# A change to a kernel

A Trainium2 kernel in raw Bass. Each change is traced through the code before it is run; then its result is given, and at the end why.

## The inputs

From the reference program:

~~~python
kernel_name = 'mk_decoder_postln_d1_seqx_r4_1db7b8'
~~~

The reference program's inputs, by name, type and shape:

~~~text
x: float32 [8, 512, 256]
ctx_1024: float32 [8, 512, 256]
L0_attn_Wq: float32 [256, 256]
L0_attn_Wkv: float32 [256, 512]
L0_attn_q_g: float32 [16]
L0_attn_q_b: float32 [16]
L0_attn_k_g: float32 [16]
L0_attn_k_b: float32 [16]
L0_attn_Wwin: float32 [256, 32]
L0_attn_bwin: float32 [32]
L0_attn_Wout: float32 [256, 256]
L0_ffn_router_w: float32 [8, 256]
L0_ffn_expert_w1: float32 [8, 1024, 256]
L0_ffn_expert_w2: float32 [8, 256, 1024]
~~~

## The kernel

This version passes the check below. Parts that the changes do not touch are left out, as marked.

~~~python
from contextlib import ExitStack
import concourse.bass as bass
from concourse import mybir
F32 = mybir.dt.float32
I32 = mybir.dt.int32
U32 = mybir.dt.uint32
BF16 = mybir.dt.bfloat16
F16 = mybir.dt.float16
ALU = mybir.AluOpType
ACT = mybir.ActivationFunctionType
AX = mybir.AxisListType
P = 128
B, L, E = 8, 512, 256
T = B * L
C = E // P
H, D = 16, 16
K = 17
R = K // 2
CHUNK = T // P
ROWS = CHUNK + 2 * R
GROUPS = 4
GROUP = CHUNK // GROUPS
PER = L // CHUNK
QKVW = 3 * E + 2 * H
EPS = 1e-5
SCALE = D ** -0.5
PENALTY = 1e4
W0 = (K + 1) // 2
WEIGHT_LOADS = 16 * (4 * C + 5 + 2)
QT = L // P
TILES = T // P
MASKED = 1e10
LOW = 10856
N_EXP, TOP, F = 8, 2, 1024
FB = F // P
EW = C * F
PIECES = CHUNK
PIECE = N_EXP * EW // PIECES
F32_BIAS, F32_MANT = 127, 23
TOP_BITS = 15
X_BITS = 11
SLOTS = TOP * T // P + N_EXP
EXP_BITS = N_EXP.bit_length() - 1
PART = TOP * T // P // 4
AT_IDENT = 0
AT_REACH = AT_IDENT + P
AT_MASK = AT_REACH + K
AT_BELOW = AT_MASK + P
AT_COUNT = AT_BELOW + P
AT_TILE = AT_COUNT + P
AT_ROW = AT_TILE + TOP * TILES
AT_SPILL = AT_ROW + 1
N_CONST = AT_SPILL + 1
def host_consts():
# ... lines 55 to 67 left out
    return np.ascontiguousarray(np.concatenate(parts, axis=1).astype(np.float32))
def steps(eng, n, body, peeled=2, start=0, unrolled=2):
    first = max(start, peeled)
    for t in range(start, first):
        body(t, t % 2, t // 2)
    if first < n:
        with eng.Fori(first // unrolled, n // unrolled) as i:
            for v in range(unrolled):
                body(unrolled * i + v, v % 2, unrolled // 2 * i + v // 2)
def quads(eng, n, body, peeled=4):
    for t in range(peeled):
        body(t, t % 4, t // 4)
    with eng.Fori(peeled // 4, n // 4) as i:
        for v in range(4):
            body(4 * i + v, v, i)
def past(t, k):
    return not isinstance(t, int) or t >= k
def group(ap, g):
    return ap[:, g * GROUP:(g + 1) * GROUP]
def row(ap, t):
    return ap[:, bass.ds(t, 1)]
def decoder_layer(nc, x, x_steps, ctx, ctx_t, Wq, Wkv, q_g, q_b, k_g, k_b, Wwin, bwin, Wout,
                  router_t, w1_t, w2_t, shape_consts, out):
    stack = ExitStack()
    with stack:
        def sb(name, shape, dt=F32):
            return stack.enter_context(nc.sbuf_tensor(name, shape, dt))
        def sem(name):
            return stack.enter_context(nc.semaphore(name))
        x1_dram = nc.dram_tensor("x1_dram", [T, E], F32, kind="Internal").ap()
# ... lines 98 to 100 left out
        arena = sb("arena", [P, LOW + (CHUNK + 2 * ROWS) * E])
# ... lines 102 to 105 left out
        def carve(region, start, *shape):
            n = 1
            for m in shape:
                n *= m
            names = " ".join("abcd"[:len(shape)])
            ap = region[:, start:start + n]
            if len(shape) > 1:
                ap = ap.rearrange(f"p ({names}) -> p {names}", **dict(zip("abcd", shape)))
            return ap
        def next_low(phase, *shape):
            start = low_used.get(phase, 0)
            n = 1
            for m in shape:
                n *= m
            low_used[phase] = start + n
            assert start + n <= LOW, (phase, start + n)
            return carve(low, start, *shape)
# ... lines 123 to 130 left out
        x2_dram = nc.dram_tensor("x2_dram", [T, E], F32, kind="Internal").ap()
# ... lines 132 to 152 left out
        slot_src = carve(mid, keep_at, SLOTS).bitcast(I32)
        slot_dst = carve(mid, keep_at + SLOTS, SLOTS).bitcast(I32)
# ... lines 155 to 171 left out
        slot_pair = carve(mid, rest_at, SLOTS).bitcast(I32)
# ... lines 173 to 178 left out
        sum_dram = nc.dram_tensor("sum_dram", [T + P, E], F32, kind="Internal").ap()
        sum_group = sum_dram[0:T, :].rearrange("(g l) e -> g l e", l=QT * P)
        out_group = out.rearrange("(g l) e -> g l e", l=QT * P)
        gate_dram = nc.dram_tensor("gate_dram", [TOP * T, 1], F32, kind="Internal").ap()
        w_f32 = carve(big, 0, N_EXP, 2, EW)
        arena16 = arena[:, :].bitcast(F16)
        w_low = arena16[:, 2 * LOW:2 * LOW + 4 * N_EXP * EW].rearrange("p (e k x) -> p e k x", k=2, x=2 * EW)
        w_high = arena16[:, 2 * LOW - EW:2 * LOW - EW + 4 * N_EXP * EW].rearrange("p (e k x) -> p e k x", k=2, x=2 * EW)
        w_parts = arena16[:, 2 * LOW - EW:2 * LOW - EW + 4 * N_EXP * EW].rearrange("p (e k x) -> p e k x", k=4, x=EW)
        scale_at = rest_at + 2 * TOP * TILES
        scale_bits = carve(mid, scale_at, 8).bitcast(I32)
        w_scale = carve(mid, scale_at, 8)
        w1_scale, w2_scale, up_scale, hid_scale, y_scale1, y_scale2 = (w_scale[:, k:k + 1] for k in range(6))
        w_exp = carve(mid, scale_at + 8, 2).bitcast(I32)
        assert scale_at + 10 <= 2 * K * E
        src_col = next_low("experts", 4, 1).bitcast(I32)
        dst_col = next_low("experts", 4, 1).bitcast(I32)
        pair_col = next_low("experts", 4, 1).bitcast(I32)
        gate_col = next_low("experts", 4, 1)
        rows = next_low("experts", 4, E)
        rows_hi = next_low("experts", 2, E // 2).bitcast(F16)
        rows_lo = next_low("experts", 2, E // 2).bitcast(F16)
        hid = next_low("experts", 2, F)
        hid_hi = next_low("experts", 2, F // 2).bitcast(F16)
        hid_lo = next_low("experts", 2, F // 2).bitcast(F16)
        y_side = next_low("experts", 2, E)
        y_rows = next_low("experts", 4, E)
        assert low_used["experts"] <= LOW - EW // 2
        sum3 = next_low("end", 2, QT, E)
        out_rows = next_low("end", 2, QT, E)
        stats3 = next_low("end", 2, QT, 6)
        mean3 = next_low("end", 2, QT)
        rstd3 = next_low("end", 2, QT)
        q_all = carve(big, 0, CHUNK, E)
        k_all = carve(big, CHUNK * E, ROWS, E)
        v_all = carve(big, (CHUNK + ROWS) * E, ROWS, E)
        qk_prod = mid[:, 0:K * E]
        av_prod = [carve(mid, K * E, W0, E), carve(mid, (K + W0) * E, K - W0, E)]
        act_qk = carve(mid, 0, 2, 2 * E)
        cen_qk = carve(mid, 4 * E, 2, 2 * E)
        sq_qk = carve(mid, 8 * E, 2, 2 * E)
        head_var = carve(mid, 12 * E, CHUNK, 2 * H)
# ... lines 221 to 249 left out
        psum = stack.enter_context(nc.psum_tensor("psum", [P, 8, 512], F32))
# ... lines 251 to 288 left out
        moment_step = sem("moment_step")
# ... lines 290 to 294 left out
        prob_made = sem("prob_made")
        head_mean_summed = sem("head_mean_summed")
        silu_y_made = sem("silu_y_made")
        res_summed = sem("res_summed")
        qk_multiplied = sem("qk_multiplied")
        qk_summed = sem("qk_summed")
        penalised = sem("penalised")
        peak_found = sem("peak_found")
        total_found = sem("total_found")
        pool_waited = sem("pool_waited")
        dve_waited = sem("dve_waited")
        normed2 = sem("normed2")
        stats2_done = sem("stats2_done")
        stats3_done = sem("stats3_done")
        slot_hits = sem("slot_hits")
        slot_tiles = sem("slot_tiles")
        x1t_done = sem("x1t_done")
        tok_copied = sem("tok_copied")
        s_done = sem("s_done")
# ... lines 314 to 351 left out
        spot_int = sem("spot_int")
        spot_parts = sem("spot_parts")
        spot_back = sem("spot_back")
        rows_marked = sem("rows_marked")
        slots_marked = sem("slots_marked")
        table_done = sem("table_done")
        slot_step = sem("slot_step")
        routed = sem("routed")
        past_made = sem("past_made")
        src_copied = sem("src_copied")
        dst_copied = sem("dst_copied")
        rows_t_done = sem("rows_t_done")
        rows_high = sem("rows_high")
        rows_low = sem("rows_low")
        up_done = sem("up_done")
        gelu_done = sem("gelu_done")
        hid_high = sem("hid_high")
        hid_low = sem("hid_low")
        down_done = sem("down_done")
        y_copied = sem("y_copied")
        y_beside = sem("y_beside")
        gates_turned = sem("gates_turned")
        gates_copied = sem("gates_copied")
        f_tables_stored = sem("f_tables_stored")
        pair_copied = sem("pair_copied")
        gate_loaded = [sem("gate_loaded0"), sem("gate_loaded1"), sem("gate_loaded2"), sem("gate_loaded3")]
        out_ready = sem("out_ready")
        shift3_made = sem("shift3_made")
        x1_loaded = [sem("x1_loaded0"), sem("x1_loaded1")]
        ctx_loaded = [sem("ctx_loaded0"), sem("ctx_loaded1")]
        out_stored = [sem("out_stored0"), sem("out_stored1")]
        rows_loaded = [sem("rows_loaded0"), sem("rows_loaded1"), sem("rows_loaded2"), sem("rows_loaded3")]
        x2_stored = [sem("x2_stored0"), sem("x2_stored1")]
        y_loaded = [sem("y_loaded0"), sem("y_loaded1")]
        y_added = sem("y_added")
        block = stack.enter_context(nc.Block())
        @block.sync
        def _(sp):
            sp.dma_start(consts[:, :], shape_consts).then_inc(weights_loaded, 16)
            for c in range(C):
                for w, a in ((Wq, 0), (Wkv, E), (Wwin, 3 * E)):
                    sp.dma_start(w_in[:, c, a:a + w.shape[1]], w[c * P:(c + 1) * P, :]).then_inc(weights_loaded, 16)
                sp.dma_start(w_out[:, c, :], Wout[c * P:(c + 1) * P, :]).then_inc(weights_loaded, 16)
# ... lines 395 to 399 left out
            def load_x_step(t, u, i):
                if past(t, 2):
                    sp.wait_ge(qkv_done, t - 1)
                src = x_steps[bass.ds(t, 1)].rearrange("a (c q) p -> q (a c) p", q=P)
                sp.dma_start(x_step[:, u], src).then_inc(x_step_loaded[u], 16)
# ... lines 405 to 407 left out
            for kv, left in ((v_all, False), (v_all, True), (k_all, False), (k_all, True)):
                if kv is k_all:
                    sp.wait_ge(k_ready, GROUPS if left else R // GROUP)
                for b in range(B):
                    a, z = b * PER, (b + 1) * PER
# ... lines 413 to 416 left out
            def load_x_res(t, u, i):
                if past(t, 1):
                    sp.wait_ge(w_squared, 2 * t)
                for k, w in enumerate((w1_t, w2_t)):
                    parts = w.rearrange("e r c -> (e r c)").rearrange("(n p x) -> n p x", p=P, x=PIECE)
                    sp.dma_start(w_piece[:, k, :], parts[bass.ds(t, 1)].rearrange("a p x -> p (a x)")).then_inc(w_piece_loaded, 16)
                if past(t, 2):
                    sp.wait_ge(res_kept, t - 1)
                sp.dma_start(x_res[:, u, :], x_chunk[:, bass.ds(t, 1), :].rearrange("p a e -> p (a e)")).then_inc(x_res_loaded[u], 16)
            steps(sp, CHUNK, load_x_res)
            for g in range(GROUPS):
# ... lines 428 to 433 left out
            def load_sequence(b, u, i):
# ... lines 435 to 440 left out
                else:
                    sp.wait_ge(x1_stored, 16 * GROUPS)
                sp.dma_start(x1_n[:, u], x1_seq[bass.ds(b, 1)].rearrange(rows_of, p=P)).then_inc(x1_loaded[u], 16)
                sp.dma_start(ctx_ts[:, u], ctx_t[bass.ds(b, 1)].rearrange("a (c p) l -> p (a c) l", p=P)).then_inc(ctx_loaded[u], 16)
                sp.dma_start(ctx_sb[:, u], ctx[bass.ds(b, 1)].rearrange(rows_of, p=P)).then_inc(ctx_loaded[u], 16)
                for k, (w, x) in enumerate(((w1_t, F), (w2_t, E))):
                    sp.dma_start(w_f32[:, bass.ds(b, 1), k, :].rearrange("p a (r x) -> p (a r) x", x=x),
                                 w[bass.ds(b, 1)].rearrange("a (r p) x -> p (a r) x", p=P)).then_inc(w_loaded, 16)
                if past(b, 1):
                    store_x2(b - 1, 1 - u)
            def store_x2(b, u):
                sp.wait_ge(x2_ready, QT * (b + 1))
                sp.dma_start(x2_seq[bass.ds(b, 1)].rearrange("a (t p) e -> p (a t) e", p=P),
                             x2[:, bass.ds(QT * b, QT), :]).then_inc(x2_stored[u], 16)
            steps(sp, B, load_sequence)
            store_x2(B - 1, 1)
            for u in (0, 1):
                sp.wait_ge(x2_stored[u], 16 * (B // 2))
            sp.dma_start(sum_dram[0:T, :].rearrange("(p s) e -> p (s e)", p=P),
                         x2_dram.rearrange("(p s) e -> p (s e)", p=P)).then_inc(f_tables_stored, 16)
            sp.dma_start(sum_dram[T:T + P, :], x2_dram[0:P, :]).then_inc(f_tables_stored, 16)
            sp.wait_ge(gates_copied, 1)
            sp.dma_start(gate_dram.rearrange("(j p) a -> j (p a)", p=P),
                         gates_t[0:TOP * TILES, :]).then_inc(f_tables_stored, 16)
            def load_sums(g, u, i):
                if past(g, 2):
                    sp.wait_ge(out_ready, QT * (g - 1))
                sp.dma_start(sum3[:, u], sum_group[bass.ds(g, 1)].rearrange(
                    "a (p t) e -> p (a t) e", p=P)).then_inc(y_loaded[u], 16)
            sp.wait_ge(y_added, 16 * SLOTS)
            steps(sp, TILES // QT, load_sums)
            for u in (0, 1):
                sp.wait_ge(out_stored[u], 16 * (TILES // QT // 2))
        @block.tensor
        def _(pe):
            pe.wait_ge(weights_loaded, WEIGHT_LOADS)
            pe.wait_ge(fills_made, 2)
            def project(t, u, i):
                pe.wait_ge(x_step_loaded[u], 16 * i + 16)
                if past(t, 2):
# ... lines 481 to 512 left out
            def transpose_x1(u, c):
                for t in range(QT):
                    last = nc.tensor.transpose(psum[:, 4 + c, t * P:(t + 1) * P], x1_n[:, u, t, c * P:(c + 1) * P], ident)
                last.then_inc(x1t_done, 1)
# ... lines 517 to 557 left out
            def transpose_x2(b, b_u):
                pe.wait_ge(normed2, QT * (b + 1))
                for c in range(C):
                    for t in range(QT):
                        last = nc.tensor.transpose(psum[:, 6 + c, t * P:(t + 1) * P],
                                                   x1_n[:, b_u, t, c * P:(c + 1) * P], ident)
                last.then_inc(x2t_done, 1)
            def route(b):
                pe.wait_ge(x2t_copied, b + 1)
                for t in range(QT):
                    for c in range(C):
                        last = nc.tensor.matmul(psum[:, 7, t * N_EXP:(t + 1) * N_EXP], x2_t[:, c, t * P:(t + 1) * P],
                                                router_w[:, c, :], start=(c == 0), stop=(c == C - 1))
                last.then_inc(router_done, 1)
# ... lines 572 to 597 left out
            def block_of(w, e, k, at, n):
                return w[:, bass.ds(e, 1), k, at:at + n].rearrange("p a n -> p (a n)")
            def transpose_rows(s, v, i):
                pe.wait_ge(rows_loaded[v], 16 * i + 16)
                for c in range(C):
                    last = nc.tensor.transpose(psum[:, v % 2, c * P:(c + 1) * P], rows[:, v, c * P:(c + 1) * P], ident)
                last.then_inc(rows_t_done, 1)
            def up(u, e, j):
                dst = psum[:, 2 + 2 * u + j // 4, j % 4 * P:(j % 4 + 1) * P]
                for k, (w, x) in enumerate(((w_high, rows_hi), (w_high, rows_lo), (w_low, rows_hi))):
                    for c in range(C):
                        last = nc.tensor.matmul(dst, block_of(w, e, 0, c * F + j * P, P), x[:, u, c * P:(c + 1) * P],
                                                start=(k == 0 and c == 0), stop=(k == 2 and c == C - 1))
                return last
            def down(u, e, j):
                both = w_parts[:, bass.ds(e, 1), 2:4, j * E:(j + 1) * E].rearrange("p a k n -> p (a k) n")
                high = w_parts[:, bass.ds(e, 1), 2:3, j * E:(j + 1) * E].rearrange("p a k n -> p (a k) n")
                nc.tensor.matmul(psum[:, 6 + u, :], hid_hi[:, u, j * P:(j + 1) * P], both, start=(j == 0), stop=False,
                                 skip_group_check=True)
                return nc.tensor.matmul(psum[:, 6 + u, E:2 * E], hid_lo[:, u, j * P:(j + 1) * P], high, start=False,
                                        stop=(j == FB - 1), skip_group_check=True)
# ... lines 619 to 634 left out
            def expert(word, at):
                pair, second = divmod(at, 2)
                return (word >> (EXP_BITS * (second - 2 * pair))) & (N_EXP - 1)
            def load_word(i):
                return pe.value_load(slot_word[0:1, bass.ds(i, 1)], min_val=0, max_val=N_EXP ** 8 - 1)
            def four_lots(i):
                word = load_word(2 * i + 1)
                for v in range(4):
                    s, u = 4 * i + v, v % 2
                    transpose_rows(s, v, i)
                    products(s, u, expert(word, v - 3) if past(s, 1) else None, expert(word, v - 5) if past(s, 3) else None)
# ... lines 646 to 654 left out
        def _(act):
            def square(t, u):
                act.wait_ge(centred, t + 1)
                if past(t, 2):
                    act.wait_ge(var_done, t - 1)
                nc.scalar.activation(sq_qk[:, u, :], cen_qk[:, u, :], ACT.Square).then_inc(squared, 1)
            def silu(t, u, i):
                act.wait_ge(qkv_done, t + 1)
                if past(t, 2):
                    act.wait_ge(centred, t - 1)
                nc.scalar.activation(act_qk[:, u, :], psum[:, u, :], ACT.Silu)
                nc.scalar.activation(row(v_all, t + R), psum[:, 2 + u:3 + u, 0:E], ACT.Silu)
                nc.scalar.activation(row(win, t), psum[:, 2 + u:3 + u, E:E + 2 * H], ACT.Silu).then_inc(silu_done, 1)
                if past(t, 1):
                    square(t - 1, 1 - u)
            def head_roots(g):
                act.wait_ge(var_eps, g + 1)
                nc.scalar.activation(group(head_rstd, g), group(head_var, g), ACT.Sqrt).then_inc(root_done, 1)
# ... lines 673 to 696 left out
            def window(t, u, i):
                act.wait_ge(score_ready, t + 1)
                nc.scalar.activation(score[:, u, :], score[:, u, :], ACT.Exp, scale=SCALE).then_inc(exp_done, 1)
                if past(t, 2):
                    mixed_out(t - 2, u)
                if past(t, 3):
                    keep(t - 3, 1 - u)
                square_weights(t, u, i)
            def square_weights(t, u, i):
                act.wait_ge(w_piece_loaded, 32 * t + 32)
                for k in range(2):
                    nc.scalar.activation(w_piece[:, k, :], w_piece[:, k, :], ACT.Square,
                                         accum_out=w_squares[:, k, bass.ds(t, 1)]).then_inc(w_squared, 1)
            def keep(t, u):
                act.wait_ge(res_done, t + 1)
                nc.scalar.activation(row(q_all, t), x_res[:, u:u + 1, :], ACT.Copy)
                nc.scalar.activation(row(stats, t), bn6[:, u:u + 1, :], ACT.Copy).then_inc(res_kept, 1)
            def norm1(g):
                act.wait_ge(norm1_shift, g + 1)
                for t in range(g * GROUP, (g + 1) * GROUP):
                    nc.scalar.activation(q_all[:, t, :], q_all[:, t, :], ACT.Identity, bias=mean1[:, t:t + 1],
                                         scale=rstd1[:, t:t + 1]).then_inc(x1_ready, 1)
            for g in range(GROUPS):
                steps(act, (g + 1) * GROUP, window, 6, g * GROUP)
# ... lines 721 to 728 left out
            def copy_x1t(b):
                for c in range(C):
                    act.wait_ge(x1t_done, 2 * b + c + 1)
                    if past(b, 2):
                        act.wait_ge(router_done, b - 1)
                    nc.scalar.activation(x1_t[:, c, :], psum[:, 4 + c, :], ACT.Copy).then_inc(tok_copied, 1)
# ... lines 735 to 737 left out
                def exp(t):
                    act.wait_ge(peak_ready, 2 * b + t // (QT // 2) + 1)
                    if t >= 2:
                        act.wait_ge(pt_done, QT * b + t - 1)
                    elif past(b, 1):
                        act.wait_ge(pt_done, QT * b + t - 1)
                    nc.scalar.activation(probs[:, t % 2, 0:(t + 1) * P], psum[:, t, 0:(t + 1) * P], ACT.Exp,
                                         bias=bias2[:, u, t:t + 1], scale=1.0 / E ** 0.5,
                                         accum_out=row_sum[:, u, t:t + 1]).then_inc(exp2_done, 1)
                def copy(t):
                    act.wait_ge(pt_done, QT * b + t + 1)
                    if t < 2 and past(b, 1):
                        act.wait_ge(router_done, b)
                    if t >= 2:
                        act.wait_ge(av_done, QT * b + t - 1)
                    elif past(b, 1):
                        act.wait_ge(av_done, QT * b + t - 1)
                    nc.scalar.activation(probs_t[:, t % 2, 0:t + 1, :], psum[:, 4 + t % 2, 0:(t + 1) * P].rearrange(
                        "p (k n) -> p k n", n=P), ACT.Copy).then_inc(pt_copied, 1)
# ... lines 757 to 771 left out
            def high_part(e, k):
                act.wait_ge(w_multiplied, 2 * e + k + 1)
                if k or past(e, 1):
                    act.wait_ge(w_low_made, 2 * e + k)
                nc.scalar.activation(w_high[:, bass.ds(e, 1), k, 0:EW], w_f32[:, bass.ds(e, 1), k, :],
                                     ACT.Copy).then_inc(w_high_made, 1)
            def keep_x2(b, u):
                act.wait_ge(normed2, QT * (b + 1))
                nc.scalar.activation(x2[:, bass.ds(QT * b, QT), :], x1_n[:, u], ACT.Copy).then_inc(x2_ready, QT)
            def x2_transposed(b):
                act.wait_ge(x2t_done, b + 1)
                nc.scalar.activation(x2_t[:, :, :], psum[:, 6:8, :], ACT.Copy).then_inc(x2t_copied, 1)
# ... lines 784 to 794 left out
            nc.scalar.activation(top_v[:, 1, :], top_v[:, 1, :], ACT.Exp).then_inc(gap_exp, 1)
            def lot(s, v, i):
                u = v % 2
                act.wait_ge(rows_t_done, s + 1)
                nc.scalar.activation(rows_hi[:, u, :], psum[:, u, 0:E], ACT.Copy, scale=2.0 ** X_BITS).then_inc(rows_high, 1)
                if past(s, 3):
                    result_beside(s - 3, (v + 1) % 4, i if v == 3 else i - 1)
                if past(s, 1):
                    gelu(s - 1, 1 - u)
            def result_beside(s, v, i):
                u = v % 2
                act.wait_ge(down_done, s + 1)
                act.wait_ge(gate_loaded[v], 16 * i + 16)
                if past(s, 2):
                    act.wait_ge(y_copied, s - 1)
                nc.scalar.activation(y_side[:, u, :], psum[:, 6 + u, E:2 * E], ACT.Identity,
                                     scale=gate_col[:, v, :]).then_inc(y_beside, 1)
            def gelu(s, u):
                act.wait_ge(up_done, s + 1)
                if past(s, 2):
                    act.wait_ge(hid_low, s - 1)
                nc.scalar.activation(hid[:, u, :].rearrange("p (h f) -> p h f", h=2), psum[:, 2 + 2 * u:4 + 2 * u, :], ACT.Gelu,
                                     scale=up_scale).then_inc(gelu_done, 1)
            for i in range(TOP * TILES // PART):
                act.wait_ge(slot_tiles, i + 1)
                nc.scalar.activation(is_slot[:, i * PART:(i + 1) * PART, SLOTS:], is_slot[:, i * PART:(i + 1) * PART, SLOTS:],
                                     ACT.Copy, scale=consts[:, AT_ROW:AT_ROW + 1]).then_inc(slots_marked, 1)
            act.wait_ge(gates_turned, 1)
            nc.scalar.activation(gates_t[0:TOP * TILES, :], psum[0:TOP * TILES, 3, 0:P], ACT.Copy).then_inc(gates_copied, 1)
            act.wait_ge(routed, 1)
            quads(act, SLOTS, lot, 8)
            result_beside(SLOTS - 3, 1, SLOTS // 4 - 1)
            gelu(SLOTS - 1, 1)
            result_beside(SLOTS - 2, 2, SLOTS // 4 - 1)
            result_beside(SLOTS - 1, 3, SLOTS // 4 - 1)
            def norm3(g, u, i):
                if past(g, 2):
                    act.wait_ge(out_stored[u], 16 * i)
                act.wait_ge(shift3_made, g + 1)
                for t in range(QT):
                    nc.scalar.activation(out_rows[:, u, t, :], sum3[:, u, t, :], ACT.Identity, bias=mean3[:, u, t:t + 1],
                                         scale=rstd3[:, u, t:t + 1]).then_inc(out_ready, 1)
                act.wait_ge(out_ready, QT * (g + 1))
                act.dma_start(out_group[bass.ds(g, 1)].rearrange("a (p t) e -> p (a t) e", p=P),
                              out_rows[:, u]).then_inc(out_stored[u], 16)
            steps(act, TILES // QT, norm3)
        @block.gpsimd
        def _(pool):
            def done(ins, signal, count):
                ins.then_inc(signal, 1)
                pool.wait_ge(signal, count)
            nc.gpsimd.memset(k_all[:, 0:R, :], 0.0).then_inc(halo_zeroed, 1)
            nc.gpsimd.memset(k_all[:, R + CHUNK:ROWS, :], 0.0).then_inc(halo_zeroed, 1)
            nc.gpsimd.memset(v_all[:, 0:R, :], 0.0).then_inc(halo_zeroed, 1)
            nc.gpsimd.memset(v_all[:, R + CHUNK:ROWS, :], 0.0).then_inc(halo_zeroed, 1)
            nc.gpsimd.memset(ones_pp[:, :], 1.0).then_inc(fills_made, 1)
            nc.gpsimd.memset(minus_half[:, :], -0.5).then_inc(fills_made, 1)
            pool.wait_ge(fills_made, 2)
            def gain_qk(t, u, i):
                pool.wait_ge(centred, t + 1)
                for m, dst in enumerate((row(q_all, t), row(k_all, t + R))):
                    heads = cen_qk[:, u, m * E:(m + 1) * E].rearrange("p (h d) -> p h d", d=D)
                    nc.gpsimd.tensor_tensor(dst.rearrange("p a (h d) -> p (a h) d", d=D), heads,
                                            gains[:, m:m + 1, :].to_broadcast([P, H, D]), ALU.mult).then_inc(gained, 1)
            pool.wait_ge(weights_loaded, WEIGHT_LOADS)
            def finish_queries(g):
                pool.wait_ge(gained, 2 * GROUP * (g + 1))
                pool.wait_ge(rstd_heads, g + 1)
                part = group(q_all, g).rearrange("p s (h d) -> p s h d", d=D)
                scale = group(head_rstd, g)[:, :, 0:H].unsqueeze(3)
                done(nc.gpsimd.tensor_tensor(part, part, scale.to_broadcast([P, GROUP, H, D]), ALU.mult), q_scaled, g + 1)
                part = group(q_all, g).rearrange("p s (h d) -> p (s h) d", d=D)
                nc.gpsimd.tensor_tensor(part, part, biases[:, 0:1, :].to_broadcast([P, GROUP * H, D]), ALU.add).then_inc(q_ready, 1)
            for g in range(GROUPS):
                steps(pool, (g + 1) * GROUP, gain_qk, 2, g * GROUP)
# ... lines 870 to 885 left out
            def silu(t, u):
                pool.wait_ge(y_parts, t + 1)
                nc.gpsimd.tensor_tensor(tanh_y[:, u, :], tanh_y[:, u, :], y_sb[:, u, :], ALU.mult).then_inc(silu_y_made, 1)
            def window(t, u, i):
                pool.wait_ge(peak_found, t + 1)
                scores = score[:, u, :].rearrange("p (w h) -> p w h", h=H)
                nc.gpsimd.tensor_tensor(scores, scores, peak[:, u, :].unsqueeze(1).to_broadcast([P, K, H]),
                                        ALU.subtract).then_inc(score_ready, 1)
                if past(t, 1):
                    weigh_values(t - 1, 1 - u)
                if past(t, 2):
                    silu(t - 2, u)
            def root(var, n, count):
                pool.wait_ge(var_made, count)
                nc.gpsimd.tensor_tensor(var, var, minus_half[:, 0:n], ALU.pow).then_inc(rstd_ready, 1)
            for g in range(GROUPS):
                steps(pool, (g + 1) * GROUP, window, 6, g * GROUP)
# ... lines 903 to 908 left out
            def low_part(e, k):
                pool.wait_ge(w_high_made, 2 * e + k + 1)
                nc.gpsimd.tensor_tensor(w_low[:, bass.ds(e, 1), k, 0:EW], w_f32[:, bass.ds(e, 1), k, :],
                                        w_high[:, bass.ds(e, 1), k, 0:EW], ALU.subtract).then_inc(w_low_made, 1)
            def attend(b, u, i):
                if past(b, 2):
                    low_part(b - 2, 1)
                if past(b, 1):
                    low_part(b - 1, 0)
                root(rstd2[:, u, :], QT, GROUPS + b + 1)
# ... lines 919 to 922 left out
            for i in range(TOP * TILES // PART):
                pool.wait_ge(slot_hits, i + 1)
                pairs = slice(i * PART, (i + 1) * PART)
                nc.gpsimd.tensor_tensor(is_slot[:, pairs, 0:SLOTS], is_slot[:, pairs, SLOTS:],
                                        consts[:, AT_TILE + i * PART:AT_TILE + (i + 1) * PART].unsqueeze(2)
                                        .to_broadcast([P, PART, SLOTS]), ALU.mult).then_inc(slot_tiles, 1)
            pool.wait_ge(routed, 1)
            for u in (0, 1):
                pool.wait_ge(x2_stored[u], 16 * (B // 2))
            def lot(s, v, i):
                if past(s, 4):
                    pool.wait_ge(rows_t_done, s - 3)
                nc.gpsimd.tensor_copy(src_col[:, v, :], slot_src[:, bass.ds(s, 1)]).then_inc(src_copied, 1)
                pool.wait_ge(src_copied, s + 1).then_inc(pool_waited, 1)
                nc.gpsimd.indirect_dma_start(rows[:, v, :], None, x2_dram, bass.IndirectOffsetOnAxis(src_col[:, v, :], 0)
                                             ).then_inc(rows_loaded[v], 16)
                if past(s, 8):
                    send(s - 8, v)
                if past(s, 4):
                    fetch_gates(s - 4, v, i - 1)
            def fetch_gates(s, v, i):
                if past(s, 4):
                    pool.wait_ge(y_copied, s - 3)
                    pool.wait_ge(gate_loaded[v], 16 * i)
                else:
                    pool.wait_ge(f_tables_stored, 48)
                nc.gpsimd.tensor_copy(pair_col[:, v, :], slot_pair[:, bass.ds(s, 1)]).then_inc(pair_copied, 1)
                pool.wait_ge(pair_copied, s + 1).then_inc(pool_waited, 1)
                nc.gpsimd.indirect_dma_start(gate_col[:, v, :], None, gate_dram, bass.IndirectOffsetOnAxis(pair_col[:, v, :], 0)
                                             ).then_inc(gate_loaded[v], 16)
            def send(s, v):
                pool.wait_ge(y_copied, s + 1)
                if past(s, 1):
                    pool.wait_ge(y_added, 16 * s)
                nc.gpsimd.tensor_copy(dst_col[:, v, :], slot_dst[:, bass.ds(s, 1)]).then_inc(dst_copied, 1)
                pool.wait_ge(dst_copied, s + 1).then_inc(pool_waited, 1)
                nc.gpsimd.indirect_dma_start(sum_dram, bass.IndirectOffsetOnAxis(dst_col[:, v, :], 0), y_rows[:, v, :], None,
                                             compute_op=ALU.add).then_inc(y_added, 16)
            quads(pool, SLOTS, lot, 12)
            for s in range(SLOTS - 8, SLOTS):
                send(s, s % 4)
                if s < SLOTS - 4:
                    fetch_gates(s + 4, s % 4, s // 4 + 1)
            steps(pool, TILES // QT, lambda g, u, i: root(rstd3[:, u, :], QT, GROUPS + B + g + 1))
        @block.vector
        def _(dve):
            def done(ins, signal, count):
                ins.then_inc(signal, 1)
                dve.wait_ge(signal, count)
            def moments(st, mean, var, count):
                done(nc.vector.tensor_tensor(mean, st[:, :, 1], st[:, :, 4], ALU.subtract), moment_step, 4 * count + 1)
                done(nc.vector.tensor_tensor(var, mean, mean, ALU.mult), moment_step, 4 * count + 2)
                nc.vector.tensor_tensor(mean, st[:, :, 1], st[:, :, 4], ALU.add).then_inc(mean_added, 1)
                done(nc.vector.tensor_scalar(var, var, 0.25, EPS, ALU.mult, ALU.add), moment_step, 4 * count + 3)
                done(nc.vector.scalar_tensor_tensor(var, st[:, :, 2], 1.0 / E, var, ALU.mult, ALU.add), moment_step, 4 * count + 4)
                dve.wait_ge(mean_added, count + 1)
                nc.vector.tensor_scalar(mean, mean, 0.5, None, ALU.mult)
                nc.vector.scalar_tensor_tensor(var, st[:, :, 5], 1.0 / E, var, ALU.mult, ALU.add).then_inc(var_made, 1)
            def variance(t, u):
                dve.wait_ge(squared, t + 1).then_inc(dve_waited, 1)
                nc.vector.tensor_reduce(row(head_var, t).rearrange("p a x -> p (a x)"),
                                        sq_qk[:, u, :].rearrange("p (x d) -> p x d", d=D),
                                        op=ALU.add, axis=AX.X).then_inc(var_done, 1)
            def centre(t, u, i):
                dve.wait_ge(silu_done, t + 1)
                heads = act_qk[:, u, :].rearrange("p (x d) -> p x d", d=D)
                done(nc.vector.tensor_reduce(head_sum[:, u, :], heads, op=ALU.add, axis=AX.X), head_mean_summed, t + 1)
                if past(t, 2):
                    dve.wait_ge(gained, 2 * t - 2)
                nc.vector.scalar_tensor_tensor(cen_qk[:, u, :].rearrange("p (x d) -> p x d", d=D),
                                               head_sum[:, u, :].unsqueeze(2).to_broadcast([P, 2 * H, D]), -1.0 / D, heads,
                                               ALU.mult, ALU.add).then_inc(centred, 1)
                if past(t, 1):
                    variance(t - 1, 1 - u)
# ... lines 997 to 1025 left out
            for half in range(2):
# ... lines 1027 to 1030 left out
                dve.wait_ge(gate_args, (half + 1) * (R + 1)).then_inc(gate_arg, 1)
            dve.wait_ge(q_ready, GROUPS)
            dve.wait_ge(gate_done, 1)
            def window(t, u, i):
                queries = row(q_all, t).to_broadcast([P, K, E])
                nc.vector.tensor_tensor(qk_prod[:, :].rearrange("p (w c) -> p w c", c=E), queries,
                                        k_all[:, bass.ds(t, K), :], ALU.mult).then_inc(qk_multiplied, 1)
                if past(t, 1):
                    sum_up(t - 1, 1 - u)
# ... lines 1040 to 1060 left out
            def sum_up(t, u):
                dve.wait_ge(exp_done, t + 1)
                nc.vector.tensor_reduce(total[:, u, :], score[:, u, :].rearrange("p (w h) -> p h w", h=H), op=ALU.add,
                                        axis=AX.X).then_inc(total_found, 1)
            def invert(t, u):
                dve.wait_ge(total_found, t + 1)
                nc.vector.reciprocal(inv_total[:, u, :], total[:, u, :]).then_inc(inv_ready, 1)
            def add_x(t, u, i):
                dve.wait_ge(silu_y_made, t + 1)
                dve.wait_ge(x_res_loaded[u], 16 * i + 16)
                nc.vector.tensor_tensor(x_res[:, u, :], x_res[:, u, :], tanh_y[:, u, :], ALU.add).then_inc(res_summed, 1)
            def take_stats(t, u):
                dve.wait_ge(res_summed, t + 1)
                if past(t, 2):
                    dve.wait_ge(res_kept, t - 1)
                nc.vector.bn_stats(bn6[:, u, :], x_res[:, u, :]).then_inc(res_done, 1)
            def group_moments(g):
                part = slice(g * GROUP, (g + 1) * GROUP)
                dve.wait_ge(res_kept, (g + 1) * GROUP)
                moments(stats[:, part], mean1[:, part], rstd1[:, part], g)
            def group_shift(g):
                part = slice(g * GROUP, (g + 1) * GROUP)
                dve.wait_ge(rstd_ready, g + 1)
                nc.vector.scalar_tensor_tensor(mean1[:, part], mean1[:, part], -1.0, rstd1[:, part], ALU.mult,
                                               ALU.mult).then_inc(norm1_shift, 1)
# ... lines 1086 to 1120 left out
                def mask(t):
                    dve.wait_ge(s_done, QT * b + t + 1)
                    diag = psum[:, t, t * P:(t + 1) * P]
                    nc.vector.tensor_tensor(diag, diag, consts[:, AT_MASK:AT_MASK + P], ALU.add).then_inc(masked, 1)
                def find_peak(t):
                    dve.wait_ge(masked, QT * b + t + 1)
                    nc.vector.tensor_reduce(top_peak[:, u, t:t + 1], psum[:, t, 0:(t + 1) * P], op=ALU.max,
                                            axis=AX.X).then_inc(peak_found2, 1)
                def scale_peaks(half):
                    part = slice(half * QT // 2, (half + 1) * QT // 2)
                    dve.wait_ge(peak_found2, QT * b + part.stop)
                    nc.vector.tensor_scalar(bias2[:, u, part], top_peak[:, u, part], -1.0 / E ** 0.5, None,
                                            ALU.mult).then_inc(peak_ready, 1)
# ... lines 1134 to 1158 left out
            def scale_weights(b):
                dve.wait_ge(w_scaled, 1)
                dve.wait_ge(w_loaded, 32 * b + 32)
                for k in range(2):
                    matrix = w_f32[:, bass.ds(b, 1), k, :].rearrange("p a x -> p (a x)")
                    nc.vector.tensor_scalar(matrix, matrix, w_scale[:, k:k + 1], None, ALU.mult).then_inc(w_multiplied, 1)
            def norm2(b, u):
                dve.wait_ge(rstd_ready, GROUPS + b + 1)
                for t in range(QT):
                    nc.vector.tensor_scalar(x1_n[:, u, t, :], x1_n[:, u, t, :], mean2[:, u, t:t + 1], rstd2[:, u, t:t + 1],
                                            ALU.subtract, ALU.mult).then_inc(normed2, 1)
# ... lines 1170 to 1208 left out
            def lots_done(ins):
                nonlocal n_lots
                n_lots += 1
                done(ins, lots_step, n_lots)
# ... lines 1213 to 1268 left out
            def slot_done(ins):
                nonlocal n_slot
                n_slot += 1
                done(ins, slot_step, n_slot)
# ... lines 1273 to 1279 left out
            nc.vector.scalar_tensor_tensor(slot_dst, slot_f[:, 2, :], consts[:, AT_SPILL:AT_SPILL + 1], slot_src, ALU.mult,
                                           ALU.add).then_inc(routed, 1)
            def lot(s, v, i):
                u = v % 2
                dve.wait_ge(rows_high, s + 1)
                nc.vector.scalar_tensor_tensor(rows_lo[:, u, :], psum[:, u, 0:E], 2.0 ** X_BITS, rows_hi[:, u, :], ALU.mult,
                                               ALU.subtract).then_inc(rows_low, 1)
                if past(s, 3):
                    result_out(s - 3, (v + 1) % 4, i if v == 3 else i - 1)
                if past(s, 1):
                    split_hidden(s - 1, 1 - u)
            def split_hidden(s, u):
                dve.wait_ge(gelu_done, s + 1)
                if past(s, 2):
                    dve.wait_ge(down_done, s - 1)
                done(nc.vector.tensor_scalar(hid_hi[:, u, :], hid[:, u, :], hid_scale, None, ALU.mult), hid_high, s + 1)
                nc.vector.scalar_tensor_tensor(hid_lo[:, u, :], hid[:, u, :], hid_scale, hid_hi[:, u, :], ALU.mult,
                                               ALU.subtract).then_inc(hid_low, 1)
            def result_out(s, v, i):
                dve.wait_ge(down_done, s + 1)
                if past(s, 4):
                    dve.wait_ge(y_added, 16 * (s - 3))
                dve.wait_ge(gate_loaded[v], 16 * i + 16)
                dve.wait_ge(y_beside, s + 1)
                nc.vector.scalar_tensor_tensor(y_rows[:, v, :], psum[:, 6 + v % 2, 0:E], gate_col[:, v, :], y_side[:, v % 2, :],
                                               ALU.mult, ALU.add).then_inc(y_copied, 1)
            dve.wait_ge(routed, 1)
            quads(dve, SLOTS, lot, 8)
            result_out(SLOTS - 3, 1, SLOTS // 4 - 1)
            split_hidden(SLOTS - 1, 1)
            result_out(SLOTS - 2, 2, SLOTS // 4 - 1)
            result_out(SLOTS - 1, 3, SLOTS // 4 - 1)
            def finish(g, u, i):
                dve.wait_ge(y_loaded[u], 16 * i + 16)
                if past(g, 1):
                    shift3(g - 1, 1 - u)
                for t in range(QT):
                    nc.vector.bn_stats(stats3[:, u, t, :], sum3[:, u, t, :]).then_inc(stats3_done, 1)
                dve.wait_ge(stats3_done, QT * (g + 1))
                moments(stats3[:, u], mean3[:, u, :], rstd3[:, u, :], GROUPS + B + g)
            def shift3(g, u):
                dve.wait_ge(rstd_ready, GROUPS + B + g + 1)
                nc.vector.scalar_tensor_tensor(mean3[:, u, :], mean3[:, u, :], -1.0, rstd3[:, u, :], ALU.mult,
                                               ALU.mult).then_inc(shift3_made, 1)
            steps(dve, TILES // QT, finish)
            shift3(TILES // QT - 1, 1)
def kernel(x, ctx_1024, L0_attn_Wq, L0_attn_Wkv, L0_attn_q_g, L0_attn_q_b, L0_attn_k_g, L0_attn_k_b, L0_attn_Wwin,
           L0_attn_bwin, L0_attn_Wout, L0_ffn_router_w, L0_ffn_expert_w1, L0_ffn_expert_w2):
    import numpy as np
    import concourse.bacc as bacc
    from concourse.bass_utils import run_bass_kernel_spmd
    laid = np.ascontiguousarray
    tokens = np.asarray(x).reshape(T, E)
    ctx = np.asarray(ctx_1024)
    arrays = {
        "x": laid(tokens),
        "x_steps": laid(tokens.reshape(P, CHUNK, E).transpose(1, 2, 0)),
        "ctx": laid(ctx),
        "ctx_t": laid(ctx.transpose(0, 2, 1)),
        "Wq": laid(L0_attn_Wq), "Wkv": laid(L0_attn_Wkv),
        "q_g": laid(L0_attn_q_g), "q_b": laid(L0_attn_q_b), "k_g": laid(L0_attn_k_g), "k_b": laid(L0_attn_k_b),
        "Wwin": laid(L0_attn_Wwin), "bwin": laid(L0_attn_bwin), "Wout": laid(L0_attn_Wout),
        "router_t": laid(np.asarray(L0_ffn_router_w).T),
        "w1_t": laid(np.asarray(L0_ffn_expert_w1).transpose(0, 2, 1)),
        "w2_t": laid(np.asarray(L0_ffn_expert_w2).transpose(0, 2, 1)),
        "shape_consts": host_consts(),
    }
    nc = bacc.Bacc("TRN2", target_bir_lowering=False, num_devices=1)
    aps = {n: nc.dram_tensor(n, a.shape, mybir.dt.from_np(a.dtype), kind="ExternalInput").ap() for n, a in arrays.items()}
    out = nc.dram_tensor("out", (T, E), F32, kind="ExternalOutput").ap()
    decoder_layer(nc, out=out, **aps)
    got = run_bass_kernel_spmd(nc, [arrays], core_ids=[0])
    return got.results[0]["out"].reshape(B, L, E)
~~~

## The check

Each version is built for the chip and then run in the instruction-level simulator with its race detector on. The run must end, and the outputs must be finite and agree with the reference within bounds. A version can fail by a data race, a semaphore race, a deadlock, NaN or inf, wrong values, a read of memory that it has not written, or a refusal by the build. The simulator fills memory that was never written with NaN and refuses most reads of bytes that still belong to an earlier tile.

## Change 1, to the kernel above

~~~diff
--- before.py
+++ after.py
@@ -191,9 +191,6 @@
         w1_scale, w2_scale, up_scale, hid_scale, y_scale1, y_scale2 = (w_scale[:, k:k + 1] for k in range(6))
         w_exp = carve(mid, scale_at + 8, 2).bitcast(I32)
         assert scale_at + 10 <= 2 * K * E
-        src_col = next_low("experts", 4, 1).bitcast(I32)
-        dst_col = next_low("experts", 4, 1).bitcast(I32)
-        pair_col = next_low("experts", 4, 1).bitcast(I32)
         gate_col = next_low("experts", 4, 1)
         rows = next_low("experts", 4, E)
         rows_hi = next_low("experts", 2, E // 2).bitcast(F16)
@@ -204,7 +201,7 @@
         y_side = next_low("experts", 2, E)
         y_rows = next_low("experts", 4, E)
         assert low_used["experts"] <= LOW - EW // 2
-        sum3 = next_low("end", 2, QT, E)
+        sum3 = next_low("end", 4, QT, E)
         out_rows = next_low("end", 2, QT, E)
         stats3 = next_low("end", 2, QT, 6)
         mean3 = next_low("end", 2, QT)
@@ -301,7 +298,6 @@
         penalised = sem("penalised")
         peak_found = sem("peak_found")
         total_found = sem("total_found")
-        pool_waited = sem("pool_waited")
         dve_waited = sem("dve_waited")
         normed2 = sem("normed2")
         stats2_done = sem("stats2_done")
@@ -358,8 +354,6 @@
         slot_step = sem("slot_step")
         routed = sem("routed")
         past_made = sem("past_made")
-        src_copied = sem("src_copied")
-        dst_copied = sem("dst_copied")
         rows_t_done = sem("rows_t_done")
         rows_high = sem("rows_high")
         rows_low = sem("rows_low")
@@ -373,7 +367,6 @@
         gates_turned = sem("gates_turned")
         gates_copied = sem("gates_copied")
         f_tables_stored = sem("f_tables_stored")
-        pair_copied = sem("pair_copied")
         gate_loaded = [sem("gate_loaded0"), sem("gate_loaded1"), sem("gate_loaded2"), sem("gate_loaded3")]
         out_ready = sem("out_ready")
         shift3_made = sem("shift3_made")
@@ -382,7 +375,7 @@
         out_stored = [sem("out_stored0"), sem("out_stored1")]
         rows_loaded = [sem("rows_loaded0"), sem("rows_loaded1"), sem("rows_loaded2"), sem("rows_loaded3")]
         x2_stored = [sem("x2_stored0"), sem("x2_stored1")]
-        y_loaded = [sem("y_loaded0"), sem("y_loaded1")]
+        y_loaded = [sem(f"y_loaded{v}") for v in range(4)]
         y_added = sem("y_added")
         block = stack.enter_context(nc.Block())
         @block.sync
@@ -462,13 +455,13 @@
             sp.wait_ge(gates_copied, 1)
             sp.dma_start(gate_dram.rearrange("(j p) a -> j (p a)", p=P),
                          gates_t[0:TOP * TILES, :]).then_inc(f_tables_stored, 16)
-            def load_sums(g, u, i):
-                if past(g, 2):
-                    sp.wait_ge(out_ready, QT * (g - 1))
-                sp.dma_start(sum3[:, u], sum_group[bass.ds(g, 1)].rearrange(
-                    "a (p t) e -> p (a t) e", p=P)).then_inc(y_loaded[u], 16)
+            def load_sums(g, v):
+                if g >= 4:
+                    sp.wait_ge(out_ready, QT * (g - 3))
+                sp.dma_start(sum3[:, v], sum_group[g].rearrange("(p t) e -> p t e", p=P)).then_inc(y_loaded[v], 16)
             sp.wait_ge(y_added, 16 * SLOTS)
-            steps(sp, TILES // QT, load_sums)
+            for g in range(TILES // QT):
+                load_sums(g, g % 4)
             for u in (0, 1):
                 sp.wait_ge(out_stored[u], 16 * (TILES // QT // 2))
         @block.tensor
@@ -827,17 +820,18 @@
             gelu(SLOTS - 1, 1)
             result_beside(SLOTS - 2, 2, SLOTS // 4 - 1)
             result_beside(SLOTS - 1, 3, SLOTS // 4 - 1)
-            def norm3(g, u, i):
-                if past(g, 2):
-                    act.wait_ge(out_stored[u], 16 * i)
+            def norm3(g, u, v):
+                if g >= 2:
+                    act.wait_ge(out_stored[u], 16 * (g // 2))
                 act.wait_ge(shift3_made, g + 1)
                 for t in range(QT):
-                    nc.scalar.activation(out_rows[:, u, t, :], sum3[:, u, t, :], ACT.Identity, bias=mean3[:, u, t:t + 1],
+                    nc.scalar.activation(out_rows[:, u, t, :], sum3[:, v, t, :], ACT.Identity, bias=mean3[:, u, t:t + 1],
                                          scale=rstd3[:, u, t:t + 1]).then_inc(out_ready, 1)
                 act.wait_ge(out_ready, QT * (g + 1))
-                act.dma_start(out_group[bass.ds(g, 1)].rearrange("a (p t) e -> p (a t) e", p=P),
+                act.dma_start(out_group[g].rearrange("(p t) e -> p t e", p=P),
                               out_rows[:, u]).then_inc(out_stored[u], 16)
-            steps(act, TILES // QT, norm3)
+            for g in range(TILES // QT):
+                norm3(g, g % 2, g % 4)
         @block.gpsimd
         def _(pool):
             def done(ins, signal, count):
@@ -929,41 +923,33 @@
             pool.wait_ge(routed, 1)
             for u in (0, 1):
                 pool.wait_ge(x2_stored[u], 16 * (B // 2))
-            def lot(s, v, i):
-                if past(s, 4):
+            def fetch_rows(s, v):
+                if s >= 4:
                     pool.wait_ge(rows_t_done, s - 3)
-                nc.gpsimd.tensor_copy(src_col[:, v, :], slot_src[:, bass.ds(s, 1)]).then_inc(src_copied, 1)
-                pool.wait_ge(src_copied, s + 1).then_inc(pool_waited, 1)
-                nc.gpsimd.indirect_dma_start(rows[:, v, :], None, x2_dram, bass.IndirectOffsetOnAxis(src_col[:, v, :], 0)
+                nc.gpsimd.indirect_dma_start(rows[:, v, :], None, x2_dram, bass.IndirectOffsetOnAxis(slot_src[:, s:s + 1], 0)
                                              ).then_inc(rows_loaded[v], 16)
-                if past(s, 8):
-                    send(s - 8, v)
-                if past(s, 4):
-                    fetch_gates(s - 4, v, i - 1)
-            def fetch_gates(s, v, i):
-                if past(s, 4):
+            def fetch_gates(s, v):
+                if s >= 4:
                     pool.wait_ge(y_copied, s - 3)
-                    pool.wait_ge(gate_loaded[v], 16 * i)
                 else:
                     pool.wait_ge(f_tables_stored, 48)
-                nc.gpsimd.tensor_copy(pair_col[:, v, :], slot_pair[:, bass.ds(s, 1)]).then_inc(pair_copied, 1)
-                pool.wait_ge(pair_copied, s + 1).then_inc(pool_waited, 1)
-                nc.gpsimd.indirect_dma_start(gate_col[:, v, :], None, gate_dram, bass.IndirectOffsetOnAxis(pair_col[:, v, :], 0)
+                nc.gpsimd.indirect_dma_start(gate_col[:, v, :], None, gate_dram, bass.IndirectOffsetOnAxis(slot_pair[:, s:s + 1], 0)
                                              ).then_inc(gate_loaded[v], 16)
             def send(s, v):
                 pool.wait_ge(y_copied, s + 1)
-                if past(s, 1):
+                if s:
                     pool.wait_ge(y_added, 16 * s)
-                nc.gpsimd.tensor_copy(dst_col[:, v, :], slot_dst[:, bass.ds(s, 1)]).then_inc(dst_copied, 1)
-                pool.wait_ge(dst_copied, s + 1).then_inc(pool_waited, 1)
-                nc.gpsimd.indirect_dma_start(sum_dram, bass.IndirectOffsetOnAxis(dst_col[:, v, :], 0), y_rows[:, v, :], None,
+                nc.gpsimd.indirect_dma_start(sum_dram, bass.IndirectOffsetOnAxis(slot_dst[:, s:s + 1], 0), y_rows[:, v, :], None,
                                              compute_op=ALU.add).then_inc(y_added, 16)
-            quads(pool, SLOTS, lot, 12)
-            for s in range(SLOTS - 8, SLOTS):
-                send(s, s % 4)
-                if s < SLOTS - 4:
-                    fetch_gates(s + 4, s % 4, s // 4 + 1)
-            steps(pool, TILES // QT, lambda g, u, i: root(rstd3[:, u, :], QT, GROUPS + B + g + 1))
+            for s in range(SLOTS + 8):
+                if s < SLOTS:
+                    fetch_rows(s, s % 4)
+                if s >= 8:
+                    send(s - 8, s % 4)
+                if 4 <= s < SLOTS + 4:
+                    fetch_gates(s - 4, s % 4)
+            for g in range(TILES // QT):
+                root(rstd3[:, g % 2, :], QT, GROUPS + B + g + 1)
         @block.vector
         def _(dve):
             def done(ins, signal, count):
@@ -1309,19 +1295,20 @@
             split_hidden(SLOTS - 1, 1)
             result_out(SLOTS - 2, 2, SLOTS // 4 - 1)
             result_out(SLOTS - 1, 3, SLOTS // 4 - 1)
-            def finish(g, u, i):
-                dve.wait_ge(y_loaded[u], 16 * i + 16)
-                if past(g, 1):
+            def finish(g, u, v):
+                dve.wait_ge(y_loaded[v], 16 * (g // 4) + 16)
+                if g:
                     shift3(g - 1, 1 - u)
                 for t in range(QT):
-                    nc.vector.bn_stats(stats3[:, u, t, :], sum3[:, u, t, :]).then_inc(stats3_done, 1)
+                    nc.vector.bn_stats(stats3[:, u, t, :], sum3[:, v, t, :]).then_inc(stats3_done, 1)
                 dve.wait_ge(stats3_done, QT * (g + 1))
                 moments(stats3[:, u], mean3[:, u, :], rstd3[:, u, :], GROUPS + B + g)
             def shift3(g, u):
                 dve.wait_ge(rstd_ready, GROUPS + B + g + 1)
                 nc.vector.scalar_tensor_tensor(mean3[:, u, :], mean3[:, u, :], -1.0, rstd3[:, u, :], ALU.mult,
                                                ALU.mult).then_inc(shift3_made, 1)
-            steps(dve, TILES // QT, finish)
+            for g in range(TILES // QT):
+                finish(g, g % 2, g % 4)
             shift3(TILES // QT - 1, 1)
 def kernel(x, ctx_1024, L0_attn_Wq, L0_attn_Wkv, L0_attn_q_g, L0_attn_q_b, L0_attn_k_g, L0_attn_k_b, L0_attn_Wwin,
            L0_attn_bwin, L0_attn_Wout, L0_ffn_router_w, L0_ffn_expert_w1, L0_ffn_expert_w2):
~~~

### Trace

1. The hunks, in order.
 - Expert carves: `src_col`, `dst_col`, `pair_col` go. The later "experts" buffers move down 12 words.
 - `sum3` grows from 2 to 4 slots, so `out_rows`, `stats3`, `mean3`, `rstd3` move up; those four keep 2 slots.
 - Semaphores `pool_waited`, `src_copied`, `dst_copied`, `pair_copied` go. `y_loaded` becomes four.
 - Sync: `load_sums(g, v)` uses slot g % 4, and its wait becomes `out_ready >= QT * (g - 3)` from g = 4.
 - Activation: `norm3` reads `sum3[:, v]`, with `mean3`, `rstd3`, `out_rows` still at u = g % 2.
 - Pool: lots are unrolled. Indirect DMAs take offsets from `slot_src`, `slot_pair`, `slot_dst` columns, and the `gate_loaded` wait goes.
 - Vector: `finish` waits `y_loaded[v]` and reads `sum3[:, v]`, with `stats3`, `mean3`, `rstd3` at u.

2. Space. TILES = 4096/128 = 32 and QT = 4, so there are 8 groups. Phase "end" holds 4·4·256 = 4096, plus 2·4·256 = 2048, plus 48 + 8 + 8, which is 6208 words against LOW = 10856. Phase "experts" only shrinks. Both fit.

3. Does the larger "end" region land on expert buffers still in use? The new layout of experts ends at word 7172 (`gate_col` 4, `rows` 1024, two halves of 256, `hid` 2048, two of 1024, `y_side` 512, `y_rows` 1024). The sums load only after `sp.wait_ge(y_added, 16 * SLOTS)`. The 72 sends each follow `y_copied`, which follows `down_done`, `gate_loaded` and `y_beside`. Every expert reader is therefore finished, and the Vector and Activation writes into this region come after `y_loaded`. That wait closes it.

4. Pool order after unrolling. SLOTS = 8192/128 + 8 = 72 and the loop has 80 trips. s = 0 fetches rows 0. s = 4 fetches rows 4 and gates 0. s = 8 fetches rows 8, sends 0, fetches gates 4. s = 71 fetches rows 71, sends 63, fetches gates 67. s = 72 sends 64 and fetches gates 68, as the old tail did. s = 75 fetches gates 71, and s = 79 sends 71 from slot 79 % 4 = 3 = 71 % 4. All 72 of each are issued, in the old order.

5. Offsets straight from the slot tables. `slot_dst` is written by the instruction carrying `.then_inc(routed, 1)`, and Pool waits `routed >= 1` before all lots. The old copies read the same columns of `slot_src` and `slot_pair` after the same wait and up to the same late lots, so the tables already had to live that long. The offset is an int32 [128, 1] column in SBUF, the same shape as `src_col[:, v, :]`. With the copies gone, their three completion waits guard nothing that remains. Whether left-out Pool lines name `pool_waited` cannot be seen; the verdict does not lean on it.

6. The dropped `pool.wait_ge(gate_loaded[v], 16 * i)`. Could two gate fetches be in flight on one semaphore? `fetch_gates(4)` waits `y_copied >= 1`. That increment is on `result_out(0)`, which itself waited `gate_loaded[0] >= 16`. The first fetch has landed in full, and `y_beside >= 1` covers Activation's read of `gate_col[0]`. The same holds at s = 71 through `y_copied >= 68`. Ordered transitively.

7. The rows and the sends. `fetch_rows(4)` waits `rows_t_done >= 1`, covering the read of `rows[0]` and the landing of its load. `send(s)` still waits `y_added >= 16*s`, so one accumulating DMA is in flight at a time. No fault there.

8. `sum3` with four slots. Load 4 refills slot 0 after `out_ready >= 4`, so `norm3(0)` has finished its reads; that norm follows `shift3(0)`, which follows the root, the moments and the statistics of group 0. Load 7 waits `out_ready >= 16`, the end of `norm3(3)`. Counts on `y_loaded[v]` are 16 for g = 0..3 and 32 for g = 4..7, which matches `16 * (g // 4) + 16`. The second load of a slot follows the consumption of the first, so the increments cannot mix. `out_rows` is guarded by `out_stored[u] >= 16 * (g // 2)`: 16 at g = 2, 48 at g = 6. Sound.

9. `mean3` and `rstd3` still have two slots, while the loads run four ahead. What now keeps `finish(g)` from overwriting `mean3[:, u]` before `norm3(g - 2)` has read it? In the old code the load of group g waited `out_ready >= QT * (g - 1)`, meaning `norm3(g - 2)` was complete, and `finish(g)` waited for that load. The buffer was protected through the load. Now load 2 has no `out_ready` wait at all.

10. Hand run on Vector. `finish(0)`: `y_loaded[0] >= 16`, statistics, moments write `mean3[0]`, `rstd3[0]`. `finish(1)`: `y_loaded[1] >= 16`, `shift3(0)` waits the root of group 0 and raises `shift3_made` to 1, then moments write slot 1. `finish(2)`: `y_loaded[2] >= 16`, `shift3(1)` waits the root of group 1, four `bn_stats`, `stats3_done >= 12`, then `moments(stats3[:, 0], mean3[:, 0, :], rstd3[:, 0, :], ...)`. Its first instruction writes `mean3[:, 0, :]` and its second writes `rstd3[:, 0, :]`.
 Activation meanwhile runs `norm3(0)` after `shift3_made >= 1`: four activations with `bias=mean3[:, 0, t:t + 1]` and `scale=rstd3[:, 0, t:t + 1]`, raising `out_ready` to 4.

11. Is there any other path from `norm3(0)` to `moments` of group 2? The waits on Vector are `y_loaded[2]`, `rstd_ready`, `stats3_done`, `moment_step` and `mean_added`. `rstd_ready` comes from Pool's `root`, whose only wait is `var_made`, from Vector. `y_loaded[2]` comes from a load that waited only on `y_added`. None passes through Activation's `out_ready`, `shift3_made` points the other way, and `out_stored` is waited on only by Activation and Sync. The Trainium skill's architecture overview says engines run in parallel and are ordered by semaphores alone, so the read and the write stay unordered.

12. Later trips. `finish(4)` waits on load 4, which implies `norm3(0)` but not `norm3(2)`, which reads slot 0. `finish(7)` implies `norm3(3)` but not `norm3(5)`, which reads slot 1. The gap is one pair of groups on every trip from 2 to 7. Activation can fall behind because `norm3(2)` waits for a store before it starts, so a wrong mean may also appear; the missing order exists whatever the timing.

13. `stats3` also has two slots, but Vector alone writes and reads it, with `moment_step` and later waits between, so it adds nothing.

14. Weighing. The Pool rewrite, the four-slot `sum3` and the semaphore counts close. The two-slot `mean3` and `rstd3` lost the only wait that protected them when the load's bound moved from g − 1 to g − 3. The first meeting is `moments` of group 2 against `norm3(0)`, on SBUF bytes, ordered by nothing. Wrong values depend on timing; the unordered pair does not, so a data race is the forecast.

Verdict before the run: it fails with a data race (chance of passing: 4 in 100).

### Result

The version failed with a data race.

~~~text
RaceCondition: Single-core race (core 0)
WRITE(arena) without proper synchronization with prior op READ(arena) which is Activation instruction #782, but this WRITE is only synchronized with Activation instructions through #781.
Prior Instruction I-6532 : ACT Activation wait:S[shift3_made]>=1 out=[dt.float32@arena_set+4096:[[43624, 128], [1, 256]]] in=[dt.float32@arena_set:[[43624, 128], [1, 256]], dt.float32@arena_set+6192:[[43624, 128], [1, 1]], dt.float32@arena_set+6200:[[43624, 128], [1, 1]], 0] func=ActivationFunctionType.Identity  update:S[out_ready]++1
Current Instruction I-10536 : DVE TensorTensor wait:S[stats3_done]>=12 out=[dt.float32@arena_set+6192:[[43624, 128], [1, 4]]] in=[dt.float32@arena_set+6145:[[43624, 128], [6, 4]], dt.float32@arena_set+6148:[[43624, 128], [6, 4]]] op=AluOpType.subtract  update:S[moment_step]++1
~~~

## Trying a fix

Steps 9 to 11 found it: the message's DVE subtract, with `stats3_done` at 12, is group 2's first moment; it writes word 6192, `mean3` slot 0, while `norm3(0)`, Activation #782, reads it. Vector itself needs an `out_ready` wait, keeping four-deep loads; `rstd3` needs the same.

~~~diff
--- before.py
+++ after.py
@@ -1303,4 +1303,6 @@
                     nc.vector.bn_stats(stats3[:, u, t, :], sum3[:, v, t, :]).then_inc(stats3_done, 1)
                 dve.wait_ge(stats3_done, QT * (g + 1))
+                if g >= 2:
+                    dve.wait_ge(out_ready, QT * (g - 1))
                 moments(stats3[:, u], mean3[:, u, :], rstd3[:, u, :], GROUPS + B + g)
             def shift3(g, u):
~~~

At group g the new wait counts every activation through `norm3(g - 2)`, so both two-slot buffers are free before `moments`; Pool's root follows through `var_made`. No cycle arises: `norm3(g - 2)` needs `shift3(g - 2)`, issued in `finish(g - 1)`, and a store of group g - 4. No space or increment changes, and loads still run four ahead. The remaining risk is a later fault that the first stop hid. Chance of passing: 93 in 100.

The patched version passed the check.

The pass confirms the cause; the patched version was not run on a chip. The patch cures the fault: `moments` of group g now follows `norm3(g - 2)`, and the loads still run four ahead. It gives up computing a group's moments while that norm is unfinished. "Vector itself needs an `out_ready` wait" is too strong: four slots for `mean3` and `rstd3`, indexed by g % 4, would be ordered through the load's wait.

## Why change 1 failed

Before the change, the load's wait for `QT * (g - 1)` protected the two-slot `mean3` and `rstd3` as well, through `finish(g)`. The rule comes from the code and the Trainium skill's architecture overview: only semaphores order engines, and unsynchronised access to the same memory is a real hazard. A chip could therefore normalise group 0 with group 2's moments (not run).

The trace in hindsight. The forecast of a data race was right. Steps 9 to 11 decided it, and they hold. The message also bears out step 2's layout: `out_rows` begins at word 4096, `mean3` at 6192 and `rstd3` at 6200. The patched version keeps the Pool rewrite, the dropped `gate_loaded` wait and two-slot `stats3`, and passes, which agrees with steps 5, 6, 7 and 13 for this check. Step 12's later trips were not reported, as the run stopped at the first pair.

To carry over. When one buffer is deepened and its refill wait is relaxed to match, list every other buffer that the old wait protected through a chain, and find what still orders its last reads before the next write.
